# A change to a kernel

A Trainium2 kernel in raw Bass for eight cores. Each change is traced through the code before it is run; then its result is given, and at the end why.

## The inputs

From the reference program:

~~~python
kernel_name = 'mk_seq_postln_d1_jaxref_2048_fbcebd'
def setup_inputs(seed: int = 0):
    np.random.seed(seed)
    _w = jnp.asarray
    def _L0_attn_setup():
        import jax, jax.numpy as jnp
        import numpy as np
        D_MODEL = 2048
        N_HEADS = 16
        HEAD_DIM = D_MODEL // N_HEADS
        NEG_BIG = -1e+30
        key = jax.random.key(seed)
        ks = jax.random.split(key, 9)
        B, T = (2, 2048)
        s_in = 1.0 / np.sqrt(D_MODEL)
        s_hd = 1.0 / np.sqrt(D_MODEL)
        return {'q_input': jax.random.normal(ks[0], (B, T, D_MODEL), dtype=jnp.float32), 'Wq': jax.random.normal(ks[1], (D_MODEL, D_MODEL), dtype=jnp.float32) * s_in, 'bq': jnp.zeros((D_MODEL,), dtype=jnp.float32), 'Wk': jax.random.normal(ks[2], (HEAD_DIM, D_MODEL), dtype=jnp.float32) * s_in, 'bk': jnp.zeros((HEAD_DIM,), dtype=jnp.float32), 'Wv': jax.random.normal(ks[3], (HEAD_DIM, D_MODEL), dtype=jnp.float32) * s_in, 'bv': jnp.zeros((HEAD_DIM,), dtype=jnp.float32), 'Wo': jax.random.normal(ks[4], (D_MODEL, D_MODEL), dtype=jnp.float32) * s_hd, 'bo': jnp.zeros((D_MODEL,), dtype=jnp.float32)}
    _L0_attn_in = _L0_attn_setup()
    def _L0_ffn_setup():
        import jax, jax.numpy as jnp
        import numpy as np
        B, S, D, H = (4, 2048, 2048, 8192)
        def fwht(x):
            orig_shape = x.shape
            n = orig_shape[-1]
            x = x.reshape(-1, n)
            h = 1
            while h < n:
                xb = x.reshape(-1, n // (2 * h), 2, h)
                a = xb[:, :, 0, :]
                b = xb[:, :, 1, :]
                x = jnp.stack([a + b, a - b], axis=2).reshape(-1, n)
                h *= 2
            scale = jnp.asarray(1.0 / np.sqrt(n), dtype=x.dtype)
            return (x * scale).reshape(orig_shape)
        key = jax.random.key(seed)
        kx, k1, k2, k3 = jax.random.split(key, 4)
        x = jax.random.normal(kx, (B, S, D), dtype=jnp.float32)
        W1 = jax.random.normal(k1, (H, D), dtype=jnp.float32) * (1.0 / np.sqrt(D))
        W2 = jax.random.normal(k2, (D, H), dtype=jnp.float32) * (1.0 / np.sqrt(H))
        W3 = jax.random.normal(k3, (H, D), dtype=jnp.float32) * (1.0 / np.sqrt(D))
        return {'x': x, 'W1': W1, 'W2': W2, 'W3': W3}
    _L0_ffn_in = _L0_ffn_setup()
    _d = {
        "L0_attn_q_input": _L0_attn_in["q_input"],
        "L0_attn_Wq": _L0_attn_in["Wq"],
        "L0_attn_bq": _L0_attn_in["bq"],
        "L0_attn_Wk": _L0_attn_in["Wk"],
        "L0_attn_bk": _L0_attn_in["bk"],
        "L0_attn_Wv": _L0_attn_in["Wv"],
        "L0_attn_bv": _L0_attn_in["bv"],
        "L0_attn_Wo": _L0_attn_in["Wo"],
        "L0_attn_bo": _L0_attn_in["bo"],
        "L0_ffn_W1": _L0_ffn_in["W1"],
        "L0_ffn_W2": _L0_ffn_in["W2"],
        "L0_ffn_W3": _L0_ffn_in["W3"],
    }
    _x0 = _d["L0_attn_q_input"]
    _d["L0_attn_q_input"] = jax.random.normal(jax.random.fold_in(jax.random.key(seed), 1), (2, 4096, 2048), dtype=_x0.dtype)
    del _x0
    return _d
~~~

## The kernel

This version passes the check below. Parts that the changes do not touch are left out, as marked.

~~~python
import contextlib
import numpy as np
import ml_dtypes
import concourse.bass as bass
import concourse.mybir as mybir
from concourse.alu_op_type import AluOpType as ALU
from concourse.bass_utils import run_bass_kernel_spmd
F32 = mybir.dt.float32
BF16 = mybir.dt.bfloat16
F16 = mybir.dt.float16
U8 = mybir.dt.uint8
AF = mybir.ActivationFunctionType
AX = mybir.AxisListType
B, T, D, HN, HD, HF = 2, 4096, 2048, 16, 128, 8192
DC = D // 128
J = 8
NG = 4
SC = float(1.0 / np.sqrt(128.0))
FW = float(1.0 / np.sqrt(8192.0))
NEG = -1.0e30
EPS_LN = 1.0e-5
def build_program():
    nc = bass.Bass("TRN2", target_bir_lowering=False)
    XBT = nc.dram_tensor("XBT", [D, T], BF16, kind="ExternalInput")
    XW = nc.dram_tensor("XW", [128, DC * 1536], BF16, kind="ExternalInput")
    XOWN = nc.dram_tensor("XOWN", [1024, D], F32, kind="ExternalInput")
    WQH = nc.dram_tensor("WQH", [12, 128, DC * 128], BF16, kind="ExternalInput")
    WKS = nc.dram_tensor("WKS", [128, DC * 128], BF16, kind="ExternalInput")
    WVS = nc.dram_tensor("WVS", [128, DC * 128], BF16, kind="ExternalInput")
    WOS = nc.dram_tensor("WOS", [4, 128, 16 * 512], BF16, kind="ExternalInput")
    W1S = nc.dram_tensor("W1S", [64, 128, DC * 128], BF16, kind="ExternalInput")
    W3S = nc.dram_tensor("W3S", [64, 128, DC * 128], BF16, kind="ExternalInput")
    W2S = nc.dram_tensor("W2S", [4, 32, 128, 1024], BF16, kind="ExternalInput")
    BQC = nc.dram_tensor("BQC", [128, 16], F32, kind="ExternalInput")
    BKC = nc.dram_tensor("BKC", [128, 1], F32, kind="ExternalInput")
    BVR = nc.dram_tensor("BVR", [128, 128], F32, kind="ExternalInput")
    BOR = nc.dram_tensor("BOR", [128, D], F32, kind="ExternalInput")
    CONSTI = nc.dram_tensor("CONSTI", [128, 384], BF16, kind="ExternalInput")
    MASKI = nc.dram_tensor("MASKI", [128, 128], BF16, kind="ExternalInput")
    EPSI = nc.dram_tensor("EPSI", [128, 2], F32, kind="ExternalInput")
    OUT = nc.dram_tensor("OUT", [J, 128, D], F32, kind="ExternalOutput")
    HIDD = nc.dram_tensor("HIDD", [2, 128, 64, 512], BF16)
    stack = contextlib.ExitStack()
    with stack:
        ent = stack.enter_context
        def sem(name):
            return ent(nc.semaphore(name))
        GA = ent(nc.sbuf_tensor("GA", [128, 209920], U8))
        CB = ent(nc.sbuf_tensor("CB", [128, 384], BF16))
        BQ = ent(nc.sbuf_tensor("BQ", [128, 16], F32))
        BK = ent(nc.sbuf_tensor("BK", [128, 1], F32))
        BVB = ent(nc.sbuf_tensor("BVB", [128, 128], F32))
        RS = ent(nc.sbuf_tensor("RS", [128, 16], F32))
        LNS = ent(nc.sbuf_tensor("LNS", [128, 256], F32))
        EPSB = ent(nc.sbuf_tensor("EPSB", [128, 2], F32))
        PS = ent(nc.psum_tensor("PS", [128, 4096], F32))
# ... lines 57 to 77 left out
        dOUTR = sem("dOUTR")
        tK = sem("tK")
        tV = sem("tV")
        tQ = sem("tQ")
        tQK = sem("tQK")
        tAV = sem("tAV")
        tAT = sem("tAT")
        tO = sem("tO")
        tXT = sem("tXT")
        tG = sem("tG")
        tL = sem("tL")
        tP1 = sem("tP1")
        tP2 = sem("tP2")
        tP3 = sem("tP3")
        tP4 = sem("tP4")
        tP5 = sem("tP5")
        tP6 = sem("tP6")
        tP7 = sem("tP7")
        tH = sem("tH")
# ... lines 97 to 104 left out
        vRec = sem("vRec")
        vAN = sem("vAN")
        vAT = sem("vAT")
        vO = sem("vO")
        vBN = sem("vBN")
        vAggr = sem("vAggr")
        vNM = sem("vNM")
        vXT = sem("vXT")
        vT = sem("vT")
        vSW = sem("vSW")
# ... lines 115 to 123 left out
        vNM2 = sem("vNM2")
        sK = sem("sK")
        sQ = sem("sQ")
        sR7 = sem("sR7")
# ... lines 128 to 144 left out
        GB = GA.bitcast(BF16)
        GF = GA.bitcast(F32)
        GH = GA.bitcast(F16)
        def vb(off, n):
            return GB[:, off // 2: off // 2 + n]
        def vh(off, n):
            return GH[:, off // 2: off // 2 + n]
        def vf(off, n):
            return GF[:, off // 4: off // 4 + n]
        O_R = 0
        O_WO = 65536
        O_B = 131072
        O_C = 163840
        O_KT = 163840
        O_VP = 172032
        O_MASK = 180736
        O_PB = 181248
        O_PD = 187392
        O_AN = 191488
        O_BO = 197632
        O_XTM = 205824
        O_E = 196608
        O_XTB = 0
        O_WK = 49152
        O_WQ = 57344
        O_XW = 81920
        R = vf(O_R, J * D)
        kT = vb(O_KT, 4096)
        VW = 136
# ... lines 174 to 177 left out
        pdiag = [vb(O_PD + i * 1024, 512) for i in range(4)]
        attn = [vb(O_AN + i * 1024, 512) for i in range(2)]
        bo = vf(O_BO, 2048)
        x1tm = vh(O_XTM, 2048)
        qT4 = vb(O_B, DC * 1024).rearrange("p (k h x) -> p k h x", k=J, h=HN)
        attnT4 = qT4
        x1T4 = vh(O_B, DC * 1024).rearrange("p (k h x) -> p k h x", k=J, h=HN)
        woB = [vb(O_WO + i * 16384, 8192) for i in range(4)]
        hid = vb(O_WO, 64 * 512)
# ... lines 187 to 205 left out
        NHIN = 20
# ... lines 207 to 209 left out
        O_U = O_WO
# ... lines 211 to 217 left out
        IDN = CB[:, 0:128]
        H128 = CB[:, 128:256]
        NU = J * NG
        def n_exp(k, g):
            return NG * 4 * (k * (k + 1) // 2) + g * 4 * (k + 1)
        def n_full(k, g):
            return n_exp(k, g) - 4 * (k * NG + g)
        tiles = [(k, g, it) for k in range(J) for g in range(NG) for it in range(4 * (k + 1))]
        NT = len(tiles)
        def score_bank(n):
            return (0, 1, 7)[n % 3]
        def p_tile(k, g, it):
            if it < 4 * k:
                return pbuf[(n_full(k, g) + it) % 6]
            return pdiag[it - 4 * k]
        def cols(k, it):
            return max(0, it - 4 * k)
        def av_bank(u):
            return 2 + 2 * (u % 2)
        units = ([(0, 0), (1, 0), (0, 1), (1, 1)] + [(t, th) for t in range(2, 62) for th in (1, 0)]
                 + [(62, 0), (63, 0), (62, 1), (63, 1)])
        CLASSIC = (0, 1, 2, 3, 124, 125, 126, 127)
        def g_bank(n):
            return (2, 4, 0, 6)[n % 4]
        def h_bank(n):
            if n in CLASSIC:
                return g_bank(n)
            return abce(n // 2)[3 if n % 2 == 0 else 2]
        def kv_at(blk, v, i):
            t = 1 + 7 * (blk - 6) + 3 * v
            return t + (3 * i // 64 if v else 3 * i // 16)
        def o_from(k):
            return 23 + 79 * k
        def o_at(k, i):
            if k == J - 2 and i >= 48:
                return NT
            return o_from(k) + (72 if k == J - 2 else 54) * i // 64 + i // 16
        def rstd_at(k):
            return o_from(k) + 61
        def norm_at(k):
            return o_from(k) + 64
        def xt_at(k, c4):
            return o_from(k) + 67 + 2 * c4
        def turn_at(u):
            return 3 if u < 2 * NG else 5
        NP = 6
        def q_bank(h):
            return 2 * h
        def xt_slot(blk):
            return 2 if blk < 6 else blk - 6
        def xt_loads(blk):
            return blk + 1 if blk < 6 else 2
        def k_bank(blk):
            return 6 if blk >= 6 else 4 * (blk % 2) + 3
        def v_bank(blk):
            return 6 if blk >= 6 else 4 * (blk % 2)
        def abce(tau):
            return [4 * (tau % 2) + i for i in range(4)]
        def row_stats(k):
            return LNS[:, k * 32:k * 32 + 32]
        def s2_bank(i):
            return (1, 0, 7, 6)[i % 4]
        def heads(t):
            return t.rearrange("p (h x) -> p h x", h=4)
        def tensor(e):
            def mm(out, lhsT, rhs, start, stop, tp=None):
                if tp is None:
                    return e.matmul(out, lhsT, rhs, start=start, stop=stop,
                                    skip_group_check=True)
                return e.matmul(out, lhsT, rhs, start=start, stop=stop,
                                skip_group_check=True, tile_position=tp)
            def q_mm(h, c, w):
                for th in range(2):
                    m = mm(pb[q_bank(h) + th][:], w, xw3[:, c, th * 512:th * 512 + 512],
                           c == 0, c == DC - 1)
                if c == DC - 1:
                    m.then_inc(tQ, 1)
            def q_product(bank, w, x, start):
                for c in range(8):
                    m = mm(pb[bank][:], w[:, c * 128:c * 128 + 128], x(c), start and c == 0, c == 7)
                return m
            def q_pair(p):
                a, b, c, e4 = abce(p)
                w, w2 = wqh[2 * p % 6], wqh[(2 * p + 1) % 6]
                if p < 2:
                    e.wait_ge(sQ, 2 * p + 1)
                else:
                    e.wait_ge(sR7, p - 1)
                    e.wait_ge(vV, p - 1)
                    e.wait_ge(sK, p - 1)
                e.wait_ge(dWQH[2 * p % 6], 16 * (p // 3 + 1))
                if p == 0:
                    e.wait_ge(vU, 13)
                q_product(a, w[:, 0:1024], lambda i: ux1[:, i, :], True).then_inc(tP1, 1)
                e.wait_ge(vSW, 5 * p + 1)
                if p < 2:
                    e.wait_ge(vQ, 2 * p + 2)
                q_product(e4, qs4[p % 2], lambda i: xw3[:, i, 0:512], True).then_inc(tP4, 1)
                e.wait_ge(sSB, p + 1)
                e.wait_ge(vSW, 5 * p + 2)
# ... lines 318 to 332 left out
            def k_mm(blk, c):
                m = mm(pb[k_bank(blk)][:], wkB[:, c * 128:c * 128 + 128],
                       xtb[xt_slot(blk)][:, c * 512:c * 512 + 512], c == 0, c == DC - 1)
                if c == DC - 1:
                    m.then_inc(tK, 1)
            def v_mm(blk, i):
                kt, c = i // 16, i % 16
                m = mm(pb[v_bank(blk)][:, kt * 128:kt * 128 + 128],
                       xtb[xt_slot(blk)][:, c * 512 + kt * 128:c * 512 + kt * 128 + 128],
                       wvB[:, c * 128:c * 128 + 128], c == 0, c == DC - 1)
                if i == 63:
                    m.then_inc(tV, 1)
            def kv_block(blk):
                if blk == 0:
                    e.wait_ge(dWK, 16)
                    e.wait_ge(dWV, 16)
                e.wait_ge(dXTB[xt_slot(blk)], 16 * xt_loads(blk))
                e.wait_ge(sS4, blk + 1)
                for c in range(DC):
                    k_mm(blk, c)
                e.wait_ge(sR7, blk + 1)
                for i in range(64):
                    v_mm(blk, i)
# ... lines 356 to 362 left out
            def turn(u):
                e.wait_ge(vAN, u + 1)
                for j in range(4):
                    m = mm(pb[av_bank(u)][:, j * 128:j * 128 + 128],
                           attn[u % 2][:, j * 128:j * 128 + 128], IDN, True, True)
                m.then_inc(tAT, 1)
            def av(k, g, it):
                u = k * NG + g
                nn = n_exp(k, g) + it
                if it == 0 and u >= 2:
                    e.wait_ge(vAT, u - 1)
                if it == 0 and g == 0:
                    e.wait_ge(vV, k + 1)
                e.wait_ge(sE, nn + 1)
                for q in range(cols(k, it), 4):
                    o = av_bank(u) * 512 + q * 256
                    m = mm(PS[:, o:o + 129], p_tile(k, g, it)[:, q * 128:q * 128 + 128],
                           vP3[:, it, 0:129], it == 0 and q % 2 == 0, it == 4 * k + q)
                m.then_inc(tAV, 1)
            def o_mm(k, i, bank):
                oc, h = i // 16, i % 16
                if i == 0:
                    e.wait_ge(vAT, NG * (k + 1))
                if h == 0 and k == 0:
                    e.wait_ge(dWO[oc], 16)
                m = mm(pb[bank][:], attnT4[:, k, h, :],
                       woB[oc][:, h * 512:h * 512 + 512], h == 0, h == HN - 1)
                if h == HN - 1:
                    m.then_inc(tO, 1)
            def x1_turn(k, c4, bank):
                if c4 == 0:
                    e.wait_ge(vNM, k + 1)
                for ci in range(4):
                    c = c4 * 4 + ci
                    m = mm(pb[bank][:, ci * 128:ci * 128 + 128], x1tm[:, c * 128:c * 128 + 128], IDN,
                           True, True)
                m.then_inc(tXT, 1)
            def beside(nn):
                for blk in (6, 7):
                    for c in range(16):
                        if kv_at(blk, 0, c) == nn:
                            if c == 0:
                                e.wait_ge(dXTB[xt_slot(blk)], 16 * xt_loads(blk))
                                if blk == 6:
                                    e.wait_ge(sK, 6)
                                else:
                                    e.wait_ge(vV, 7)
                            k_mm(blk, c)
                    for i in range(64):
                        if kv_at(blk, 1, i) == nn:
                            if i == 0:
                                e.wait_ge(sK, blk + 1)
                            v_mm(blk, i)
                for k in range(J - 1):
                    for i in range(64):
                        if o_at(k, i) == nn:
                            if i == 0 and k == 0:
                                e.wait_ge(vV, 8)
                            elif i == 0:
                                e.wait_ge(vXT, 4 * k)
                            elif i % 16 == 0:
                                e.wait_ge(vO, 4 * k + i // 16)
                            o_mm(k, i, 6)
                    for c4 in range(4):
                        if k < J - 2 and xt_at(k, c4) == nn:
                            if c4 == 0:
                                e.wait_ge(vO, 4 * k + 4)
                            else:
                                e.wait_ge(vXT, 4 * k + c4)
                            x1_turn(k, c4, 6)
            e.wait_ge(dCB, 16)
            e.wait_ge(dMask, 16)
            e.wait_ge(vInit, 1)
            e.wait_ge(sR6, NP)
            e.wait_ge(vL2, NP)
            for k in range(J):
                for g in range(NG):
                    u = k * NG + g
                    for it in range(4 * (k + 1)):
                        nn = n_exp(k, g) + it
                        if g == 0 and it == 0:
                            e.wait_ge(sK, k + 1)
                        if nn == 2:
                            e.wait_ge(vV, 6)
                        if nn >= 3:
                            e.wait_ge(sE, nn - 2)
                        cs = slice(cols(k, it) * 32, 128)
                        m = mm(heads(pb[score_bank(nn)])[:, :, cs], kT[:, it * 128:it * 128 + 128],
                               qT4[:, k, 4 * g:4 * g + 4, cs], True, it < 4 * k)
                        if it >= 4 * k:
                            q4 = it - 4 * k
                            m = mm(heads(pb[score_bank(nn)])[:, :, q4 * 32:q4 * 32 + 32], IDN,
                                   heads(maskP), False, True)
                        m.then_inc(tQK, 1)
                        if nn >= 2:
                            av(*tiles[nn - 2])
                        if it == turn_at(u) and u > 0:
                            turn(u - 1)
                        beside(nn)
            av(*tiles[NT - 2])
            av(*tiles[NT - 1])
            beside(NT)
            turn(NU - 1)
            for i in range(64):
                oc = i // 16
                bank = (0, 1, 7, 6)[oc]
                if i == 48:
                    for c4 in range(4):
                        x1_turn(6, c4, 2 + c4)
                    e.wait_ge(vO, 28)
                o_mm(7, i, bank)
            def chain(n, w, bank):
                th = units[n][1]
                for c in range(DC):
                    m = mm(pb[bank][:], w[:, c * 128:c * 128 + 128],
                           x1T4[:, 4 * th:4 * th + 4, c, :], c == 0, c == DC - 1)
                return m
            def h128(n):
                e.wait_ge(vHM, n + 1)
                mm(pb[h_bank(n)][:], H128, hbuf[n % 2], True, True).then_inc(tH, 1)
            def classic(n):
                ci = CLASSIC.index(n)
                tau, th = units[n]
                if n < 2:
                    e.wait_ge(vXT, 16)
                    e.wait_ge(sXT, n + 1)
                elif n < 4:
                    e.wait_ge(sXT, 4)
                    e.wait_ge(vXT, 28)
                elif n == 124:
                    e.wait_ge(sHid, 122)
                elif n == 125:
                    e.wait_ge(sSil, 124)
                elif n == 126:
                    e.wait_ge(sSil, 122)
                else:
                    e.wait_ge(sHid, 124)
                e.wait_ge(dW1[tau % 3], 16 * (tau // 3 + 1))
                chain(n, w1b[tau % 3], g_bank(n)).then_inc(tG, 1)
                if n == 1:
                    e.wait_ge(vO, 32)
                    for c4 in range(4):
                        x1_turn(7, c4, (0, 1, 7, 6)[c4])
                if n == 124:
                    h128(122)
                elif n > 0:
                    h128(n - 1)
                if n < 2:
                    e.wait_ge(vXT, 25 + n)
                e.wait_ge(dW3[tau % 3], 16 * (tau // 3 + 1))
                chain(n, w3b[tau % 3], g_bank(n) + 1).then_inc(tL, 1)
                if n == 124:
                    h128(123)
            def product(bank, w, x, start):
                for c in range(8):
                    m = mm(pb[bank][:], w[:, c * 128:c * 128 + 128], x(c), start and c == 0, c == 7)
                return m
            def fast(tau):
                j = tau - 2 + NP
                a, b, c, e4 = abce(tau)
                if tau == 2:
                    e.wait_ge(sHid, 3)
                    e.wait_ge(vT, 16)
                else:
                    e.wait_ge(sSil, 2 * (tau - 2) + 1)
                e.wait_ge(dW1[tau % 3], 16 * (tau // 3 + 1))
                product(a, w1b[tau % 3][:, 0:1024], lambda i: tx1[:, :, i, :], True).then_inc(tP1, 1)
                h128(2 * tau - 2 if tau > 2 else 3)
                if tau > 2:
                    e.wait_ge(sHid, 2 * (tau - 2) + 1)
                e.wait_ge(vSW, 5 * j + 1)
                product(e4, ws4[tau % 2], lambda i: x1T4[:, 0:4, i, :], True).then_inc(tP4, 1)
                if tau > 2:
                    h128(2 * tau - 1)
# ... lines 537 to 539 left out
                e.wait_ge(vSW, 5 * j + 3)
                product(a, ws7[tau % 2], lambda i: x1T4[:, 4:8, 8 + i, :], False).then_inc(tP7, 1)
                e.wait_ge(sSC, j + 1)
                e.wait_ge(dW3[tau % 3], 16 * (tau // 3 + 1))
# ... lines 544 to 547 left out
                e.wait_ge(vSW, 5 * j + 5)
                product(b, ws6[tau % 2], lambda i: x1T4[:, 0:4, 8 + i, :], False).then_inc(tP6, 1)
            for n in range(4):
                classic(n)
# ... lines 552 to 555 left out
            def stage2(tg, mp):
                p = 32 * tg + mp
                e.wait_ge(dHin[p % NHIN], 16 * (p // NHIN + 1))
                if p == 0:
                    e.wait_ge(vHM, 127)
                    e.wait_ge(sHid, 127)
                elif p == 1:
                    e.wait_ge(vHM, 128)
                    e.wait_ge(sHid, 128)
                else:
                    e.wait_ge(sH2, p - 1)
                    e.wait_ge(vH2, p - 1)
                for a in range(2):
                    b = s2_bank(2 * p + a) * 512
                    for j in range(2):
                        m = mm(PS[64 * j:64 * j + 64, b:b + 512],
                               CB[64 * a:64 * a + 64, 256 + 64 * a:320 + 64 * a],
                               hin[p % NHIN][64 * a:64 * a + 64, j * 512:j * 512 + 512],
                               True, True, (64 * a, 64 * j))
                    m.then_inc(tS2, 1)
            def down(ps_, m, tt):
                tg, pair = ps_ // 4, 32 * ps_ + m // 2
                if ps_ % 4 == 0 and tt == 0:
                    i = 64 * tg + m
                    if i % 2 == 0:
# ... lines 581 to 625 left out
        def vector(e):
            e.memset(vP3[:, :, 128:129], 1.0).then_inc(vInit, 1)
            def q_out(h):
                e.wait_ge(tQ, h + 1)
                e.tensor_scalar_add(qT4[:, 4:8, h, :], heads(pb[q_bank(h) + 1]),
                                    BQ[:, h:h + 1]).then_inc(vQ, 1)
            def v_out(blk):
                e.wait_ge(tV, blk + 1)
                e.tensor_add(vP3[:, 4 * blk:4 * blk + 4, 0:128], heads(pb[v_bank(blk)]),
                             BVB[:].unsqueeze(1).to_broadcast([128, 4, 128])).then_inc(vV, 1)
            def wq_loaded(p):
                e.wait_ge(dWQH[2 * p % 6], 16 * (p // 3 + 1))
                e.wait_ge(dWQH[(2 * p + 1) % 6], 16 * (p // 3 + 1))
                if p >= 2:
                    e.wait_ge(tP6, p - 1)
            def wq_sum(p, i):
# ... lines 642 to 648 left out
                elif i == 2:
                    m = e.tensor_add(qs7[q], a11, a12)
                elif i == 3:
                    m = e.tensor_add(qs5[q], a21, a22)
                else:
                    m = e.tensor_add(qs6[q], a12, a22)
                m.then_inc(vSW, 1)
            def x_sum(c, i):
# ... lines 657 to 659 left out
                if i == 1:
                    e.wait_ge(dXW[8 + c], 16)
                    e.wait_ge(dXW[9 + c], 16)
                    m = e.tensor_sub(t1, b12, b22)
                elif i == 5:
                    m = e.tensor_sub(t5, b11, b12)
                elif i == 2:
                    e.wait_ge(vU, 2 * c + 1)
                    m = e.tensor_sub(t2, b11, t1)
                else:
                    e.wait_ge(vU, 2 * c + 3)
                    m = e.tensor_sub(t3, t2, b21)
                m.then_inc(vU, 1)
            def q_pair(p):
                a, b, c, e4 = abce(p)
                h = 4 + 2 * p
                if p < NP - 1:
                    wq_loaded(p + 1)
                    for i in range(5):
                        wq_sum(p + 1, i)
                e.wait_ge(sS4, p + 1)
                e.wait_ge(tP3, p + 1)
                e.tensor_sub(qT4[:, 0:4, h + 1, :], heads(r4s), heads(pb[b])).then_inc(vL1, 1)
                e.wait_ge(tP5, p + 1)
                e.tensor_sub(qT4[:, 4:8, h + 1, :], heads(r4s), heads(pb[c])).then_inc(vL2, 1)
# ... lines 685 to 707 left out
            def divide(u):
                ps = PS[:, av_bank(u) * 512:av_bank(u) * 512 + 1024].rearrange("p (h x) -> p h x", h=4)
                rs = RS[:, (u % 2) * 8:(u % 2) * 8 + 4]
                rec = RS[:, (u % 2) * 8 + 4:(u % 2) * 8 + 8]
                e.wait_ge(tAV, n_exp(*divmod(u + 1, NG)))
                e.tensor_scalar_add(rs, ps[:, :, 128], 1e-30).then_inc(vSum, 1)
                e.wait_ge(vSum, u + 1)
                e.reciprocal(rec, rs).then_inc(vRec, 1)
                e.wait_ge(vRec, u + 1)
                if u >= 2:
                    e.wait_ge(tAT, u - 1)
                e.tensor_mul(heads(attn[u % 2]), ps[:, :, 0:128],
                             rec.unsqueeze(2).to_broadcast([128, 4, 128])).then_inc(vAN, 1)
            def turned(u):
                k, g = u // NG, u % NG
                e.wait_ge(tAT, u + 1)
                e.tensor_copy(attnT4[:, k, 4 * g:4 * g + 4, :].rearrange("p h (q x) -> p h q x", q=4),
                              pb[av_bank(u)].rearrange("p (q h x) -> p h q x", q=4, h=4)).then_inc(vAT, 1)
            def o_out(k, oc, bank):
                r = R[:, k * 2048 + oc * 512:k * 2048 + oc * 512 + 512]
                st = row_stats(k)
                if oc == 0:
                    e.wait_ge(pBO, k + 1)
                e.wait_ge(tO, 4 * k + oc + 1)
                e.tensor_add(r, pb[bank][:], r).then_inc(vO, 1)
                e.wait_ge(vO, 4 * k + oc + 1)
                e.bn_stats(st[:, oc * 6:oc * 6 + 6], r).then_inc(vBN, 1)
                if oc == 3:
                    e.wait_ge(vBN, 4 * k + 4)
                    e.bn_aggr(st[:, 24:26], st[:, 0:24]).then_inc(vAggr, 1)
            def norm(k):
                st = row_stats(k)
                e.wait_ge(sRs, k + 1)
                e.wait_ge(tXT, 4 * k)
                e.tensor_scalar(x1tm, R[:, k * 2048:k * 2048 + 2048], st[:, 24:25], st[:, 27:28],
                                op0=ALU.subtract, op1=ALU.mult).then_inc(vNM, 1)
            def x1_turned(k, c4, bank):
                e.wait_ge(tXT, 4 * k + c4 + 1)
                e.tensor_copy(x1T4[:, k, c4 * 4:c4 * 4 + 4, :], heads(pb[bank])).then_inc(vXT, 1)
            def beside(nn):
                for blk in (6, 7):
                    if kv_at(blk, 1, 63) == nn:
                        v_out(blk)
                for k in range(J - 1):
                    for oc in range(4):
                        if o_at(k, 16 * oc + 15) == nn:
                            o_out(k, oc, 6)
                    if k < J - 2 and norm_at(k) == nn:
                        norm(k)
                    for c4 in range(4):
                        if k < J - 2 and xt_at(k, c4) == nn:
                            x1_turned(k, c4, 6)
            for k in range(J):
                for g in range(NG):
                    u = k * NG + g
                    for it in range(4 * (k + 1)):
                        nn = n_exp(k, g) + it
                        if it == 1 and u > 0:
                            divide(u - 1)
                        if it == turn_at(u) and u > 0:
                            turned(u - 1)
                        beside(nn)
            divide(NU - 1)
            turned(NU - 1)
            o_out(6, 3, 6)
            norm(6)
            for oc in range(3):
                o_out(7, oc, (0, 1, 7, 6)[oc])
            for c4 in (1, 3):
                x1_turned(6, c4, 2 + c4)
            o_out(7, 3, 6)
            norm(7)
            def hidden(n, lin):
                if n >= 2:
                    e.wait_ge(tH, n - 1)
                e.wait_ge(sSil, n + 1)
                e.tensor_mul(hbuf[n % 2], silu[n % 2], lin).then_inc(vHM, 1)
            def classic(n):
                e.wait_ge(tL, CLASSIC.index(n) + 1)
                hidden(n, pb[g_bank(n) + 1][:])
            def x_sums(k):
                b11, b21 = x1T4[:, k, 0:8, :], x1T4[:, k, 8:16, :]
                b12, b22 = x1T4[:, 4 + k, 0:8, :], x1T4[:, 4 + k, 8:16, :]
                e.tensor_sub(tx1[:, k], b12, b22).then_inc(vT, 1)
                e.tensor_sub(tx5[:, k], b11, b12).then_inc(vT, 1)
                e.wait_ge(vT, 4 * k + 1)
                e.tensor_sub(tx2[:, k], b11, tx1[:, k]).then_inc(vT, 1)
                e.wait_ge(vT, 4 * k + 3)
                e.tensor_sub(tx3[:, k], tx2[:, k], b21).then_inc(vT, 1)
            def w_sums(tau):
                p = tau % 2
                a11, a12 = w1b[tau % 3][:, 0:1024], w1b[tau % 3][:, 1024:2048]
                a21, a22 = w3b[tau % 3][:, 0:1024], w3b[tau % 3][:, 1024:2048]
                e.wait_ge(dW1[tau % 3], 16 * (tau // 3 + 1))
                e.wait_ge(dW3[tau % 3], 16 * (tau // 3 + 1))
                if tau >= 4:
                    e.wait_ge(tP6, NP + tau - 3)
                e.tensor_add(ws4[p], a11, a21).then_inc(vSW, 1)
                e.tensor_sub(ws2[p], a11, a22).then_inc(vSW, 1)
                e.tensor_add(ws7[p], a11, a12).then_inc(vSW, 1)
                e.tensor_add(ws5[p], a21, a22).then_inc(vSW, 1)
                e.tensor_add(ws6[p], a12, a22).then_inc(vSW, 1)
# ... lines 810 to 822 left out
            def norm_rows(k):
                st = row_stats(k)
                r = R[:, k * 2048:k * 2048 + 2048]
                e.wait_ge(pBO, k + 1)
                e.tensor_scalar(r, r, st[:, 24:25], st[:, 27:28],
                                op0=ALU.subtract, op1=ALU.mult).then_inc(vNR, 1)
            classic(0)
            x_sums(0)
            x_sums(1)
            for c4 in (1, 3):
                x1_turned(7, c4, (0, 1, 7, 6)[c4])
            e.wait_ge(sXT, 2)
            e.wait_ge(vXT, 26)
            x_sums(2)
            classic(1)
            e.wait_ge(sXT, 4)
            e.wait_ge(vXT, 28)
            x_sums(3)
            w_sums(2)
            classic(2)
            norm_rows(6)
            norm_rows(7)
            classic(3)
            for tau in range(2, 62):
                fast(tau)
            for n in range(124, 128):
                classic(n)
            def s2_out(i):
                m = i % 64
                e.wait_ge(tS2, i + 1)
                e.tensor_copy(hid[:, m * 512:m * 512 + 512], pb[s2_bank(i)][:]).then_inc(vH2, 1)
            def quarter(ps_, tt):
                k, dq = 4 * (ps_ // 4) + tt, ps_ % 4
                if tt < 3:
                    e.wait_ge(tDend, 3 * ps_ + tt + 1)
                else:
                    e.wait_ge(tW2, 32 * (ps_ + 1))
                r = R[:, k * 2048 + dq * 512:k * 2048 + dq * 512 + 512]
                if k < 6:
                    e.wait_ge(pNM, k + 1)
                else:
                    e.wait_ge(vNR, k - 5)
                e.tensor_add(r, pb[2 + tt][:], r).then_inc(vD, 1)
                e.wait_ge(vD, 4 * ps_ + tt + 1)
                e.bn_stats(row_stats(k)[:, dq * 6:dq * 6 + 6], r).then_inc(vBN2, 1)
            def normalise(k):
                st = row_stats(k)
                x = R[:, k * 2048 + 1024:k * 2048 + 2048]
                e.wait_ge(vBN2, 16 * (k // 4) + 12 + k % 4 + 1)
                e.bn_aggr(st[:, 24:26], st[:, 0:24]).then_inc(vAggr2, 1)
                e.wait_ge(sRs2, k + 1)
                e.wait_ge(vAggr2, k + 1)
                e.tensor_scalar(st[:, 28:29], st[:, 24:25], st[:, 27:28], -1.0,
                                op0=ALU.mult, op1=ALU.mult).then_inc(vNB2, 1)
                e.tensor_scalar(x, x, st[:, 24:25], st[:, 27:28],
                                op0=ALU.subtract, op1=ALU.mult).then_inc(vNM2, 1)
# ... lines 879 to 896 left out
        def scalar(e):
            def q_out(h):
                e.wait_ge(tQ, h + 1)
                e.activation(qT4[:, 0:4, h, :], heads(pb[q_bank(h)]), AF.Identity,
                             bias=BQ[:, h:h + 1]).then_inc(sQ, 1)
            def k_out(blk):
                e.wait_ge(tK, blk + 1)
                e.activation(kT[:, blk * 512:blk * 512 + 512], pb[k_bank(blk)][:], AF.Identity,
                             bias=BK[:]).then_inc(sK, 1)
            def q_pair(p):
                a, b, c, e4 = abce(p)
# ... lines 908 to 930 left out
            for p in range(NP):
                q_pair(p)
                k_out(p)
            full = [n_exp(k, g) + it for k in range(J) for g in range(NG) for it in range(4 * k)]
            def full_at(f):
                return full[f]
            def rstd(k):
                st = row_stats(k)
                e.wait_ge(vAggr, k + 1)
                e.activation(st[:, 26:27], st[:, 25:26], AF.Ln, bias=EPSB[:, 1:2]).then_inc(sLn, 1)
                e.wait_ge(sLn, k + 1)
                e.activation(st[:, 27:28], st[:, 26:27], AF.Exp, scale=-0.5).then_inc(sRs, 1)
            def x1_turned(k, c4, bank):
                e.wait_ge(tXT, 4 * k + c4 + 1)
                e.copy(x1T4[:, k, c4 * 4:c4 * 4 + 4, :], heads(pb[bank])).then_inc(sXT, 1)
            e.wait_ge(vInit, 1)
            e.wait_ge(dEPS, 16)
            for k in range(J):
                for g in range(NG):
                    u = k * NG + g
                    for it in range(4 * (k + 1)):
                        nn = n_exp(k, g) + it
                        e.wait_ge(tQK, nn + 1)
                        if it >= 4 * k:
                            if u >= 1:
                                e.wait_ge(tAV, n_exp(k, g) - 4 + it - 4 * k + 1)
                        else:
                            f = n_full(k, g) + it
                            if f >= 6:
                                e.wait_ge(tAV, full_at(f - 6) + 1)
                        q4 = cols(k, it)
                        e.activation(p_tile(k, g, it).rearrange("p (q h x) -> p h q x", q=4, h=4)[:, :, q4:4, :],
                                     pb[score_bank(nn)].rearrange("p (h q x) -> p h q x", q=4, h=4)[:, :, q4:4, :],
                                     AF.Exp, scale=SC).then_inc(sE, 1)
                        for blk in (6, 7):
                            if kv_at(blk, 0, 15) == nn:
                                k_out(blk)
                        for kn in range(J - 2):
                            if rstd_at(kn) == nn:
                                rstd(kn)
            rstd(6)
            for c4 in (0, 2):
                x1_turned(6, c4, 2 + c4)
            rstd(7)
            def hid_out(n):
                e.wait_ge(tH, n + 1)
                if n >= 4:
                    e.wait_ge(dHst[n % 4], 16 * (n // 4))
                e.activation(hst[n % 4], pb[h_bank(n)][:], AF.Identity,
                             scale=FW if n in CLASSIC else -FW).then_inc(sHid, 1)
            def gate(n, bank):
                if n >= 2:
                    e.wait_ge(vHM, n - 1)
                e.activation(silu[n % 2], pb[bank][:], AF.Silu).then_inc(sSil, 1)
            def classic(n):
                e.wait_ge(tG, CLASSIC.index(n) + 1)
                gate(n, g_bank(n))
                if n == 1:
                    for c4 in (0, 2):
                        x1_turned(7, c4, (0, 1, 7, 6)[c4])
                if n == 124:
                    hid_out(122)
                    hid_out(123)
                elif n > 0:
                    hid_out(n - 1)
            def fast(tau):
# ... lines 997 to 1001 left out
                e.copy(pb[b][:], pb[a][:]).then_inc(sSB, 1)
                hid_out(2 * tau - 2 if tau > 2 else 3)
                e.wait_ge(tP4, j + 1)
                e.wait_ge(vL2, j)
# ... lines 1006 to 1020 left out
            def s2_out(i):
                m = i % 64
                e.wait_ge(tS2, i + 1)
                e.copy(hid[:, m * 512:m * 512 + 512], pb[s2_bank(i)][:]).then_inc(sH2, 1)
            def normalise(k):
                st = row_stats(k)
                x = R[:, k * 2048:k * 2048 + 1024]
                e.wait_ge(vAggr2, k + 1)
                e.activation(st[:, 26:27], st[:, 25:26], AF.Ln, bias=EPSB[:, 1:2]).then_inc(sLn2, 1)
                e.wait_ge(sLn2, k + 1)
                e.activation(st[:, 27:28], st[:, 26:27], AF.Exp, scale=-0.5).then_inc(sRs2, 1)
                e.wait_ge(sRs2, k + 1)
                e.wait_ge(vNB2, k + 1)
                e.activation(x, x, AF.Identity, bias=st[:, 28:29],
                             scale=st[:, 27:28]).then_inc(sNM2, 1)
# ... lines 1036 to 1043 left out
        def gpsimd(e):
# ... lines 1045 to 1051 left out
            for h in range(12):
                if h >= 6:
                    e.wait_ge(vSW, 5 * (h // 2 - 2))
                    e.wait_ge(tP3 if h % 2 else tP1, h // 2 - 2)
                e.dma_start(wqh[h % 6], WQH[h]).then_inc(dWQH[h % 6], 16)
            e.wait_ge(tP6, NP)
# ... lines 1058 to 1060 left out
            def bias(k):
                r = R[:, k * 2048:k * 2048 + 2048]
                e.wait_ge(dR[min(k, 2)], 16 if k < 2 else 96)
                e.tensor_add(r, r, bo).then_inc(pBO, 1)
            def norm(k):
                st = row_stats(k)
                r = R[:, k * 2048:k * 2048 + 2048]
                e.wait_ge(vNM, k + 1)
                e.tensor_scalar(r, r, st[:, 24:25], st[:, 27:28],
                                op0=ALU.subtract, op1=ALU.mult).then_inc(pNM, 1)
            bias(0)
            bias(1)
            for k in range(6):
                norm(k)
                if k < 3:
                    bias(2 * k + 2)
                    bias(2 * k + 3)
            e.wait_ge(tAV, NT)
            e.wait_ge(pBO, 8)
            for tau in range(3):
                e.dma_start(w1b[tau], W1S[tau]).then_inc(dW1[tau], 16)
                e.dma_start(w3b[tau], W3S[tau]).then_inc(dW3[tau], 16)
            for tau in range(3, 64):
# ... lines 1084 to 1089 left out
                if tau < 5:
                    e.wait_ge(tL, tau)
                else:
                    e.wait_ge(tP3, NP + tau - 4)
                e.dma_start(w3b[tau % 3], W3S[tau]).then_inc(dW3[tau % 3], 16)
            e.wait_ge(pBO, 8)
            for i in range(64):
                tg, mp = i // 32, i % 32
                if i == 0:
                    for sl in range(4):
                        e.wait_ge(dHst[sl], 16 * (32 if sl < 2 else 31))
                if i == 4:
                    e.wait_ge(tL, 8)
# ... lines 1103 to 1118 left out
        def sync(e):
# ... lines 1120 to 1123 left out
            def xt_load(blk, c, n):
                src = XBT.rearrange("(c p) s -> p c s", p=128)[:, c:c + n, blk * 512:blk * 512 + 512]
                e.dma_start(xtb[xt_slot(blk)].rearrange("p (c s) -> p c s", c=16)[:, c:c + n, :], src
                            ).then_inc(dXTB[xt_slot(blk)], 16)
# ... lines 1128 to 1140 left out
            def r_load(k):
                e.dma_start(R[:, k * 2048:k * 2048 + 2048],
                            XOWN[k * 128:k * 128 + 128, :]).then_inc(dR[min(k, 2)], 16)
            e.dma_start(woB[0], WOS[0]).then_inc(dWO[0], 16)
            e.wait_ge(tV, 6)
            r_load(0)
            e.dma_start(woB[1], WOS[1]).then_inc(dWO[1], 16)
            r_load(1)
            e.dma_start(woB[2], WOS[2]).then_inc(dWO[2], 16)
            e.dma_start(woB[3], WOS[3]).then_inc(dWO[3], 16)
            e.wait_ge(tV, 8)
            for k in range(2, 8):
                r_load(k)
            def w2_load(pair):
                dq, mp = (pair // 32) % 4, pair % 32
                e.dma_start(w2b[pair % NW2], W2S[dq, mp]).then_inc(dW2[pair % NW2], 16)
            for n in range(128):
                tau, th = units[n]
                e.wait_ge(sHid, n + 1)
                e.dma_start(HIDD[th, :, tau], hst[n % 4]).then_inc(dHst[n % 4], 16)
                if n == 96:
                    for pair in range(5):
                        w2_load(pair)
# ... lines 1164 to 1181 left out
def _host_inputs(inputs):
# ... lines 1183 to 1195 left out
    C = np.ascontiguousarray
    bfc = ml_dtypes.bfloat16
    WQS = C(Wq[:512].reshape(512, 16, 128).transpose(2, 1, 0)).astype(bfc)
    WQH = C(Wq[512:].reshape(12, 128, 16, 128).transpose(0, 3, 2, 1)).reshape(12, 128, 2048).astype(bfc)
    WOS = C(Wo.reshape(4, 512, 16, 128).transpose(0, 3, 2, 1)).reshape(4, 128, 16 * 512).astype(bfc)
    WKS = C(Wk.reshape(128, 16, 128).transpose(2, 1, 0)).reshape(128, 16 * 128).astype(bfc)
    WVS = C(Wv.reshape(128, 16, 128).transpose(2, 1, 0)).reshape(128, 16 * 128).astype(bfc)
# ... lines 1203 to 1210 left out
    CONST = np.zeros((128, 384), dtype=bf)
    CONST[:, 0:128] = np.eye(128, dtype=bf)
    def hadamard(n):
        M = np.array([[1.0]], dtype=np.float32)
        while M.shape[0] < n:
            M = np.block([[M, M], [M, -M]])
        return M
# ... lines 1218 to 1224 left out
    for core in range(8):
# ... lines 1226 to 1233 left out
        maskP = np.tile(np.where(sp >= r * 32 + tp, NEG, 0.0).astype(f32), (1, 4)).astype(bf)
# ... lines 1235 to 1243 left out
def kernel(**inputs):
    in_maps = _host_inputs(inputs)
    nc = build_program()
    res = run_bass_kernel_spmd(nc, in_maps, core_ids=list(range(8)))
    out = np.empty((B, T, D), dtype=np.float32)
    for core in range(8):
        b, r = core // 4, core % 4
        o = np.asarray(res.results[core]["OUT"])
        out[b].reshape(8, 4, 4, 32, D)[:, :, r] = o.reshape(8, 4, 32, D)
    return out
~~~

## The check

Each version is built for the chip and then run in the instruction-level simulator with its race detector on. The run must end, and the outputs must be finite and agree with the reference within bounds. A version can fail by a data race, a semaphore race, a deadlock, NaN or inf, wrong values, a read of memory that it has not written, or a refusal by the build. The simulator fills memory that was never written with NaN and refuses most reads of bytes that still belong to an earlier tile.

## Change 1, to the kernel above

~~~diff
--- before.py
+++ after.py
@@ -84,6 +84,8 @@
         tAT = sem("tAT")
         tO = sem("tO")
         tXT = sem("tXT")
+        dAT = [sem("dAT%d" % i) for i in range(2)]
+        dXT = sem("dXT")
         tG = sem("tG")
         tL = sem("tL")
         tP1 = sem("tP1")
@@ -244,7 +246,7 @@
                 return g_bank(n)
             return abce(n // 2)[3 if n % 2 == 0 else 2]
         def kv_at(blk, v, i):
-            t = 1 + 7 * (blk - 6) + 3 * v
+            t = 8 + 7 * (blk - 6) + 3 * v
             return t + (3 * i // 64 if v else 3 * i // 16)
         def o_from(k):
             return 23 + 79 * k
@@ -256,10 +258,14 @@
             return o_from(k) + 61
         def norm_at(k):
             return o_from(k) + 64
-        def xt_at(k, c4):
-            return o_from(k) + 67 + 2 * c4
+        def by_dma(u):
+            return 8 <= u < NU - 1
+        def turns(u):
+            return u + 1 if u < 8 else 9
+        def moved(u):
+            return 64 * ((u - 8) // 2 + 1)
         def turn_at(u):
-            return 3 if u < 2 * NG else 5
+            return 3 if u < NG else 6
         NP = 6
         def q_bank(h):
             return 2 * h
@@ -370,7 +376,10 @@
                 u = k * NG + g
                 nn = n_exp(k, g) + it
                 if it == 0 and u >= 2:
-                    e.wait_ge(vAT, u - 1)
+                    if by_dma(u - 2):
+                        e.wait_ge(vAN, u - 1)
+                    else:
+                        e.wait_ge(vAT, turns(u - 2))
                 if it == 0 and g == 0:
                     e.wait_ge(vV, k + 1)
                 e.wait_ge(sE, nn + 1)
@@ -382,7 +391,15 @@
             def o_mm(k, i, bank):
                 oc, h = i // 16, i % 16
                 if i == 0:
-                    e.wait_ge(vAT, NG * (k + 1))
+                    if k < 2:
+                        e.wait_ge(vAT, NG * (k + 1))
+                    elif k < 7:
+                        e.wait_ge(dAT[0], moved(NG * k + 2))
+                        e.wait_ge(dAT[1], moved(NG * k + 3))
+                    else:
+                        e.wait_ge(dAT[0], moved(30))
+                        e.wait_ge(dAT[1], moved(29))
+                        e.wait_ge(vAT, 9)
                 if h == 0 and k == 0:
                     e.wait_ge(dWO[oc], 16)
                 m = mm(pb[bank][:], attnT4[:, k, h, :],
@@ -418,18 +435,9 @@
                         if o_at(k, i) == nn:
                             if i == 0 and k == 0:
                                 e.wait_ge(vV, 8)
-                            elif i == 0:
-                                e.wait_ge(vXT, 4 * k)
                             elif i % 16 == 0:
                                 e.wait_ge(vO, 4 * k + i // 16)
                             o_mm(k, i, 6)
-                    for c4 in range(4):
-                        if k < J - 2 and xt_at(k, c4) == nn:
-                            if c4 == 0:
-                                e.wait_ge(vO, 4 * k + 4)
-                            else:
-                                e.wait_ge(vXT, 4 * k + c4)
-                            x1_turn(k, c4, 6)
             e.wait_ge(dCB, 16)
             e.wait_ge(dMask, 16)
             e.wait_ge(vInit, 1)
@@ -454,13 +462,13 @@
                             m = mm(heads(pb[score_bank(nn)])[:, :, q4 * 32:q4 * 32 + 32], IDN,
                                    heads(maskP), False, True)
                         m.then_inc(tQK, 1)
-                        if nn >= 2:
-                            av(*tiles[nn - 2])
-                        if it == turn_at(u) and u > 0:
+                        if nn >= 3:
+                            av(*tiles[nn - 3])
+                        if it == turn_at(u) and u > 0 and not by_dma(u - 1):
                             turn(u - 1)
                         beside(nn)
-            av(*tiles[NT - 2])
-            av(*tiles[NT - 1])
+            for t in range(NT - 3, NT):
+                av(*tiles[t])
             beside(NT)
             turn(NU - 1)
             for i in range(64):
@@ -484,11 +492,11 @@
                 ci = CLASSIC.index(n)
                 tau, th = units[n]
                 if n < 2:
-                    e.wait_ge(vXT, 16)
+                    e.wait_ge(dXT, 16 * 6)
                     e.wait_ge(sXT, n + 1)
                 elif n < 4:
                     e.wait_ge(sXT, 4)
-                    e.wait_ge(vXT, 28)
+                    e.wait_ge(vXT, 4)
                 elif n == 124:
                     e.wait_ge(sHid, 122)
                 elif n == 125:
@@ -508,7 +516,7 @@
                 elif n > 0:
                     h128(n - 1)
                 if n < 2:
-                    e.wait_ge(vXT, 25 + n)
+                    e.wait_ge(vXT, 1 + n)
                 e.wait_ge(dW3[tau % 3], 16 * (tau // 3 + 1))
                 chain(n, w3b[tau % 3], g_bank(n) + 1).then_inc(tL, 1)
                 if n == 124:
@@ -715,12 +723,15 @@
                 e.reciprocal(rec, rs).then_inc(vRec, 1)
                 e.wait_ge(vRec, u + 1)
                 if u >= 2:
-                    e.wait_ge(tAT, u - 1)
+                    if by_dma(u - 2):
+                        e.wait_ge(dAT[u % 2], moved(u - 2))
+                    else:
+                        e.wait_ge(tAT, turns(u - 2))
                 e.tensor_mul(heads(attn[u % 2]), ps[:, :, 0:128],
                              rec.unsqueeze(2).to_broadcast([128, 4, 128])).then_inc(vAN, 1)
             def turned(u):
                 k, g = u // NG, u % NG
-                e.wait_ge(tAT, u + 1)
+                e.wait_ge(tAT, turns(u))
                 e.tensor_copy(attnT4[:, k, 4 * g:4 * g + 4, :].rearrange("p h (q x) -> p h q x", q=4),
                               pb[av_bank(u)].rearrange("p (q h x) -> p h q x", q=4, h=4)).then_inc(vAT, 1)
             def o_out(k, oc, bank):
@@ -738,11 +749,14 @@
             def norm(k):
                 st = row_stats(k)
                 e.wait_ge(sRs, k + 1)
-                e.wait_ge(tXT, 4 * k)
+                if k == 7:
+                    e.wait_ge(tXT, 4)
+                else:
+                    e.wait_ge(dXT, 16 * k)
                 e.tensor_scalar(x1tm, R[:, k * 2048:k * 2048 + 2048], st[:, 24:25], st[:, 27:28],
                                 op0=ALU.subtract, op1=ALU.mult).then_inc(vNM, 1)
             def x1_turned(k, c4, bank):
-                e.wait_ge(tXT, 4 * k + c4 + 1)
+                e.wait_ge(tXT, 4 * (k - 6) + c4 + 1)
                 e.tensor_copy(x1T4[:, k, c4 * 4:c4 * 4 + 4, :], heads(pb[bank])).then_inc(vXT, 1)
             def beside(nn):
                 for blk in (6, 7):
@@ -754,17 +768,14 @@
                             o_out(k, oc, 6)
                     if k < J - 2 and norm_at(k) == nn:
                         norm(k)
-                    for c4 in range(4):
-                        if k < J - 2 and xt_at(k, c4) == nn:
-                            x1_turned(k, c4, 6)
             for k in range(J):
                 for g in range(NG):
                     u = k * NG + g
                     for it in range(4 * (k + 1)):
                         nn = n_exp(k, g) + it
-                        if it == 1 and u > 0:
+                        if it == 2 and u > 0:
                             divide(u - 1)
-                        if it == turn_at(u) and u > 0:
+                        if it == turn_at(u) and u > 0 and not by_dma(u - 1):
                             turned(u - 1)
                         beside(nn)
             divide(NU - 1)
@@ -832,11 +843,12 @@
             for c4 in (1, 3):
                 x1_turned(7, c4, (0, 1, 7, 6)[c4])
             e.wait_ge(sXT, 2)
-            e.wait_ge(vXT, 26)
+            e.wait_ge(dXT, 16 * 6)
+            e.wait_ge(vXT, 2)
             x_sums(2)
             classic(1)
             e.wait_ge(sXT, 4)
-            e.wait_ge(vXT, 28)
+            e.wait_ge(vXT, 4)
             x_sums(3)
             w_sums(2)
             classic(2)
@@ -941,7 +953,7 @@
                 e.wait_ge(sLn, k + 1)
                 e.activation(st[:, 27:28], st[:, 26:27], AF.Exp, scale=-0.5).then_inc(sRs, 1)
             def x1_turned(k, c4, bank):
-                e.wait_ge(tXT, 4 * k + c4 + 1)
+                e.wait_ge(tXT, 4 * (k - 6) + c4 + 1)
                 e.copy(x1T4[:, k, c4 * 4:c4 * 4 + 4, :], heads(pb[bank])).then_inc(sXT, 1)
             e.wait_ge(vInit, 1)
             e.wait_ge(dEPS, 16)
@@ -1151,6 +1163,18 @@
             e.wait_ge(tV, 8)
             for k in range(2, 8):
                 r_load(k)
+            def x1_move(k):
+                e.wait_ge(vNM, k + 1)
+                e.dma_start(x1T4[:, k], x1tm, transpose=True).then_inc(dXT, 16)
+            for u in range(8, NU - 1):
+                for k in range(6):
+                    if n_exp(*divmod(u, NG)) < norm_at(k) + 2 <= n_exp(*divmod(u + 1, NG)):
+                        x1_move(k)
+                k, g = u // NG, u % NG
+                e.wait_ge(vAN, u + 1)
+                for h in range(4):
+                    e.dma_start(attnT4[:, k, 4 * g + h, :].rearrange("p (q x) -> p q x", q=4),
+                                attn[u % 2][32 * h:32 * h + 32, :], transpose=True).then_inc(dAT[u % 2], 16)
             def w2_load(pair):
                 dq, mp = (pair // 32) % 4, pair % 32
                 e.dma_start(w2b[pair % NW2], W2S[dq, mp]).then_inc(dW2[pair % NW2], 16)
~~~

### Trace

1. The diff in order.
- New semaphores `dAT[0..1]` and `dXT`.
- `kv_at`: the start constant goes from 1 to 8 (K/V blocks 6 and 7, bank 6).
- `xt_at` goes; `by_dma`, `turns` and `moved` arrive; `turn_at` becomes 3 or 6.
- `av` and `o_mm`: waits on `vAN`, `vAT` and `dAT`.
- PE `beside`: the `vXT` wait and the x1 turns for k<6 go.
- Main loop: av lags by 3 instead of 2, and `turn` is skipped for moved units.
- `classic`, `norm`, `x1_turned`, `x_sums`: counts on `vXT`, `tXT` and `dXT`.
- Vector: `divide` at it==2, with the `attn` reuse wait changed.
- SP: transposing DMAs into `attnT4` and `x1T4[:, k]`.

2. DMA index mapping. PE turn plus copy gives `attnT4[d, k, 4g+h, q*32+x] = attn[32h+x, q*128+d]`. The DMA takes `attn[u % 2][32 * h:32 * h + 32, :]`, [32, 512], into a (q x) view of [128, 4, 32], which is the same element map. For x1, `x1tm` [128, 2048] goes to [128, 16, 128], also the same. Elements are 2 bytes, partition counts 32 and 128 are multiples of 16, the destination is SBUF, and SP is HWDGE: the Trainium skill's DMA page allows these. Every printed transpose is issued from SP, so that page's two-stream corruption does not arise from printed lines.

3. `dAT` counts. Units 8..30 each add 4*16 = 64. u=8 gives `moved` 64 on slot 0, u=9 gives 64 on slot 1. Slot 0 has 12 units (8..30), 768 = `moved(30)`; slot 1 has 11 (9..29), 704 = `moved(29)`. Could unit u+2 add to the count before unit u is full? Its DMAs wait `vAN >= u+3`, and `divide(u+2)` waits `dAT[u % 2]` at `moved(u)`. Closed. `dXT`: `norm(k)` waits `16 * k`, so one x1 move is in flight at a time.

4. SP order. Unit starts: u=8 48, u=11 84, u=16 160, u=20 240, u=23 312, u=26 392, u=29 480. `norm_at(k)+2` = 89, 168, 247, 326, 405, 484, so `x1_move` 0..5 come before the moves of u = 11, 16, 20, 23, 26, 29. Each is issued once. Can SP sit in `x1_move(0)` while vector needs a later move? Norm 0 runs at 87, after `divide(10)` at 86, which needs only unit 8's move. At the last one norm 5 runs at 482, `divide(28)` also at 482 needs unit 26. No cycle.

5. Output projection. o_mm k=0 starts at 23; `turn(3)` is in u=4 at it=6, nn=22. k=1 starts at 102, `turn(7)` at 54. k=2 starts at 181, `divide(11)` at 98. k=6 starts at 497, `divide(27)` at 450. k=7 waits slots 768 and 704 and `vAT` 9 (8 early turns plus unit 31). For i==0 with k>0, the remaining `elif i % 16 == 0` now waits `vO >= 4k`, which frees bank 6 after the last `o_out`. Closed.

6. Av lag 3. `av(nn-3)` waits `sE >= nn-2`, already waited by the score. The last av of unit u-1 comes at it=2, and `divide` sits at it==2; `turn` at it=3 follows. Exp of diagonal tile nn at k=0 needs av of nn-4, issued at PE step nn-1. `pbuf` has 6 slots, and tile f-6 is at least 6 back. No deadlock.

7. Aliases. `x1T4[:, k]` shares bytes with `attnT4[:, k]`. `x1_move(k)` waits `vNM`, which follows `sRs`, `vAggr`, `vO` and `tO` of that k, so the o_mm reads are over. `attnT4` overlays `qT4`; `vAN u+1` follows `tAV`, `sE` and `tQK` of unit u. `x_sums(0)` reads DMA-written x1 with no own wait, but vector's `norm(6)` waited `dXT >= 96` earlier. PE waits the same 96 in `classic`. `vXT` now ends at 4 and `tXT` at 8, as waited.

8. The moved K/V work and its waits. Block 6's K starts at nn=8 (was 1), V at 11, block 7 at 15 and 18, ending at 20, before o_mm at 23; bank 6 uses do not overlap. The waits that moved are `dXTB` and `e.wait_ge(sK, 6)`. In the old code the latter stood in `beside(1)`, before the score of nn=2. Did it guard anything else?

9. Score banks: `(0, 1, 7)[n % 3]`, so nn=2 writes bank 7 with start True. `k_bank(5) = 4 * 1 + 3 = 7`: block 5's K product is in bank 7, read by scalar in `k_out(5)`: `e.activation(kT[...], pb[k_bank(blk)][:], ...)`, then `sK` reaches 6. What does PE wait for before nn=2 now?
- Before the loop: `dCB`, `dMask`, `vInit`, `sR6 >= NP`, `vL2 >= NP`.
- nn=0: `sK >= 1`.
- nn=2: `vV >= 6`.
- nn=2 has no `sE` wait (`if nn >= 3`), and `beside(0)`, `beside(1)` are now empty.

10. Could one of these imply `sK >= 6`? Scalar runs `q_pair(p)` then `k_out(p)`, so `sR6`, a scalar count waited at NP like the `sR7` of `q_pair`, belongs before `k_out(5)`. `vV` 6 comes from `v_out(5)`, which waits only `tV >= 6`; that follows the v_mm, which waits `sR7 >= 6`. The `tK` increment starting `k_out(5)` precedes the v_mm on PE, but its completion is not carried back. `vL2` 6 is vector's, waiting `sS4` and `tP5`. At nn=3 `sE >= 1` would follow `k_out(5)` by scalar order, one score too late. Parts of PE's and vector's opening, scalar's `q_pair` and the DMA queues are left out; a wait on `sK` 6 there is not assumed.

11. Are banks 0 and 1 exposed too? Bank 0 is `v_bank(4)`, read by vector before its pair 5 as far as the printed order suggests, and `vL2 >= 6` covers it. Bank 4 of unit 1 is covered by `vV >= 6`. Only bank 7 is left open. The 64 v_mm make the read likely to end in time, but that is timing, not order. The PSUM page of the Trainium skill says a PE write and a ScalarE read in one bank and quadrant collide without arbitration.

12. Weighing. The DMA moves, their counts and aliases hold. The delayed `kv_at` takes the `sK >= 6` wait from in front of the nn=2 score, so the PE write to bank 7 and the scalar read in `k_out(5)` are unordered by any printed line. The forecast is a data race on PSUM bank 7; the remaining doubts are a hidden wait in the omitted lines, or a builder refusal of the transposes.

Verdict before the run: it fails with a data race (chance of passing: 23 in 100).

### Result

The version failed with a data race.

~~~text
PsumBankConflict: PSUM bank conflict (core 0): PE WRITE(PS) and the earlier Activation READ(PS) both use PSUM bank 7, partitions 0-31, and nothing orders them: the earlier instruction is Activation instruction #40 and engine PE is only synchronized with Activation instructions through #39.
Prior Instruction I-17504 : ACT Activation out=[dt.bfloat16@GA_set+84480:[[104960, 128], [1, 512]]] in=[dt.float32@PS_set+3584:[[4096, 128], [1, 512]], dt.float32@BK_set:[[1, 128], [1, 1]], 1, 0] func=ActivationFunctionType.Identity  update:S[sK]++1
Current Instruction I-1116 :  PE Matmult out=[dt.float32@PS_set+3648:[[4096, 128], [128, 4], [1, 64]]] in=[dt.bfloat16@GA_set+65600:[[104960, 128], [128, 4], [1, 64]], dt.bfloat16@GA_set+82176:[[104960, 128], [1, 128]]] start_tensor_calc=True stop_tensor_calc=False tile_size=(128, 128) tile_position=(0, 0) 
~~~

## Trying a fix

Steps 8 to 10 found it: offset 3584 is bank 7, Activation #40 is `k_out(5)`, and I-1116 at 3648 is the score of nn=2. PE is synchronized only through #39. PE needs `sK >= 6` before that score; the branch `if nn == 2` is the exact place.

~~~diff
--- before.py
+++ after.py
@@ -452,4 +452,5 @@
                             e.wait_ge(sK, k + 1)
                         if nn == 2:
+                            e.wait_ge(sK, 6)
                             e.wait_ge(vV, 6)
                         if nn >= 3:
~~~

The wait puts the read in `k_out(5)` before the first PE write to bank 7. It cannot deadlock: scalar reaches `k_out(5)` before its first exp, with the PE work it needs already issued. Bank 3 stays safe, since the first `av` waits `sE`. The remaining risk is a fault the first one hid: the transposing DMAs, their counts on `dAT` and `dXT`, or the values they place. By the printed lines these hold, so a pass is likely. Chance of passing: 81 in 100.

The patched version passed the check.

The run confirms that waiting for `sK` 6 before the nn=2 score leaves an order the check accepts; the patched version was not run on a chip. The patch cures the fault and gives up only that score's possible overlap with `k_out(5)`. The claim that it cannot deadlock rested partly on left-out lines of scalar's `q_pair`; the passing run bears it out. The wait could also stand before PE's main loop. "The first PE write to bank 7" is wrong: `k_mm(5, c)` wrote it earlier; the nn=2 score is the first score there.

## Why change 1 failed

The deciding rule is the check's: two engines may not use one PSUM bank and quadrant unless something orders them. The skill's PSUM page gives the chip's side: such a TensorE write and ScalarE read are not arbitrated, raise an error and can corrupt the read. Before the change `kv_at(6, 0, 0)` was 1, so PE's `beside(1)` ran `e.wait_ge(sK, 6)` ahead of the score and protected it.

The trace in hindsight. The forecast was right. Steps 8 and 9 decided it: the wait that left `beside(1)`, and the bank shared by block 5's K product and the nn=2 score. Step 8 is incomplete without touching the verdict: it names only `dXTB` and `e.wait_ge(sK, 6)` as the waits that moved, but `e.wait_ge(vV, 7)` and the `e.wait_ge(sK, blk + 1)` before the V products also moved seven steps later, harmlessly, since the patched version keeps them there and passes. Step 10 rested partly on left-out lines (scalar's `q_pair`, the opening of PE and vector), as did step 11's order for bank 0. The first result settles step 12's first doubt, since no hidden wait orders the pair. It also settles the second: the build took the transposes, and the patched version, with one added wait, passed the check.

To carry over. When a change moves work to a later step, list the semaphore waits that move with it, and for each ask which other access that came after it on that engine, such as a first score reusing a PSUM bank without its own wait, was relying on that wait.
